# A change to a kernel

A Trainium2 kernel in Tile. Each change is traced through the code before it is run; then its result is given, and at the end why.

## The inputs

From the reference program:

~~~python
kernel_name = 'mk_flamingo_gated_d2_seqx_r8_d89b05'
~~~

The reference program's inputs, by name, type and shape:

~~~text
x: float32 [16, 64, 256]
ctx_2048: float32 [16, 64, 256]
mask_BxS2_ik0: int32 [16, 64]
g_xattn: float32 [2]
g_ffn: float32 [2]
L0_xattn_Wq: float32 [256, 256]
L0_xattn_bq: float32 [256]
L0_xattn_Wk: float32 [256, 256]
L0_xattn_bk: float32 [256]
L0_xattn_Wv: float32 [256, 256]
L0_xattn_bv: float32 [256]
L0_xattn_Wo: float32 [256, 256]
L0_xattn_bo: float32 [256]
L0_xattn_ln_gamma: float32 [256]
L0_xattn_ln_beta: float32 [256]
L0_xattn_residual_scale: float32 []
L0_ffn_rw1: float32 [256, 128]
L0_ffn_rw2: float32 [128, 8]
L0_ffn_w1: float32 [8, 256, 1024]
L0_ffn_b1: float32 [8, 1024]
L0_ffn_w2: float32 [8, 1024, 256]
L0_ffn_b2: float32 [8, 256]
L1_ffn_gate_weight: float32 [64, 256]
L1_ffn_inv_mapping: int32 [8, 8]
L1_ffn_mask_up_W: float32 [8, 256, 8]
L1_ffn_gate_W: float32 [8, 176, 256]
L1_ffn_gate_qa: float32 [8, 8, 8, 256]
L1_ffn_gate_qb: float32 [8, 8, 176, 8]
L1_ffn_gate_scale: float32 [8, 176]
L1_ffn_up_W: float32 [8, 176, 256]
L1_ffn_up_qa: float32 [8, 8, 8, 256]
L1_ffn_up_qb: float32 [8, 8, 176, 8]
L1_ffn_up_scale: float32 [8, 176]
L1_ffn_down_W: float32 [8, 256, 176]
L1_ffn_down_qa: float32 [8, 8, 8, 176]
L1_ffn_down_qb: float32 [8, 8, 256, 8]
L1_ffn_down_scale: float32 [8, 256]
L1_ffn_sh_gate_W: float32 [352, 256]
L1_ffn_sh_up_W: float32 [352, 256]
L1_ffn_sh_down_W: float32 [256, 352]
~~~

## The kernel

This version passes the check below. Parts that the changes do not touch are left out, as marked.

~~~python
from contextlib import ExitStack
import numpy as np
import concourse.bass as bass
import concourse.tile as tile
from concourse import mybir
from concourse.bass import ts
from concourse.masks import make_identity
from concourse._compat import with_exitstack
F32 = mybir.dt.float32
I32 = mybir.dt.int32
AF = mybir.ActivationFunctionType
ALU = mybir.AluOpType
AX = mybir.AxisListType
PSUM = bass.MemoryType.PSUM
DRAM = bass.MemoryType.DRAM
P = 128
B, S, H = 16, 64, 256
NT = B * S
NJ = NT // P
NB = NT // 512
NH, HD = 16, 16
HP = NH // 2
E0, I0 = 8, 1024
NM = I0 // P
E1, F1, K1, R1, I1 = 64, 8, 8, 8, 176
IC = I1 // 2
KR = K1 * R1
ISH = 352
SH = [(0, 128), (128, 128), (256, 96)]
LIM = 1.0e4
EPS = 1e-5
BIG = 3.0e38
INORDER = {mybir.EngineType.PE, mybir.EngineType.DVE, mybir.EngineType.Activation}
WA_G, WA_U, WA_A, WA_QG, WA_QU, WA_N = 0, 352, 704, 960, 1136, 1312
WD_D, WD_A, WD_N = 0, 512, 640
WS_N = 2 * I1 + H
I2 = I1 - P
IB = 64 + I2
X_G, X_U, X_B, X_A, X_H = 0, 128, 256, 368, 496
X_Q, X_QB, X_N = 992, 1120, 1232
D_1, D_A1, D_2, D_A2, D_N = 0, 256, 320, 576, 640
CAP = NT + P
FW = 4
XG = 10
EARLY = 3
HX = H + 1
class Plan:
    def __init__(self, short):
        self.short = short
        self.ntl = 20 if short else E0 + 2 * NT // P
        self.nfirst = 14 if short else E0 + NT // P
        self.more = self.ntl - E0
        self.groups = [(0, 2), (2, 4), (4, 6), (6, 8)] if short else [(0, 4), (4, 8)]
        self.tag = "s" if short else "g"
@with_exitstack
def flamingo(ctx: ExitStack, tc: tile.TileContext, a, out):
    nc = tc.nc
    flag = ctx.enter_context(tc.tile_pool(name="flag", bufs=1))
    wrong = flag.tile([P, 1], I32, tag="wrong", name="wrong")
    network(tc, a, out, Plan(True), wrong)
    again = nc.values_load(wrong[0:1, 0:1], min_val=0, max_val=1)
    with tc.If(again != 0):
        network(tc, a, out, Plan(False), None)
@with_exitstack
def network(ctx: ExitStack, tc: tile.TileContext, a, out, plan, wrong):
    nc = tc.nc
    v, g, s, pe = nc.vector, nc.gpsimd, nc.scalar, nc.tensor
    const = ctx.enter_context(tc.tile_pool(name="const", bufs=1))
    per = ctx.enter_context(tc.tile_pool(name="per", bufs=1))
    sm = ctx.enter_context(tc.tile_pool(name="sm", bufs=3))
    ps_mm = ctx.enter_context(tc.tile_pool(name="ps_mm", bufs=4, space=PSUM))
    ps_o = ctx.enter_context(tc.tile_pool(name="ps_o", bufs=2, space=PSUM))
    ps_x = ctx.enter_context(tc.tile_pool(name="ps_x", bufs=1, space=PSUM))
    def mm():
        return ps_mm.tile([P, 512], F32, tag="mm", name="mm")
    def po():
        return ps_o.tile([P, 512], F32, tag="po", name="po")
    rt = ctx.enter_context(tc.tile_pool(name="rt", bufs=1))
    dram = ctx.enter_context(tc.tile_pool(name="dram", bufs=1, space=DRAM))
    front = ctx.enter_context(ExitStack())
    x = [per.tile([P, H], F32, tag=f"x{j}", name=f"x{j}") for j in range(NJ)]
    wa = front.enter_context(tc.tile_pool(name="wa", bufs=1))
    ctxT = wa.tile([P, 2, NT], F32, tag="ctxT", name="ctxT")
    wts = {}
    def attention_weights(n, dma):
        wts[n] = t = wa.tile([P, 2, H], F32, tag=n, name=n)
        dma(t, a[n].rearrange("(k p) o -> p k o", p=P))
    def tokens(q, dma):
        for j in range(4 * q, 4 * q + 4):
            dma(x[j], a["x"][ts(j, P), :])
    def context(q):
        for k in range(2):
            nc.sync.dma_start(ctxT[:, k, ts(q, 512)], a["ctxT"][ts(k, P), ts(q, 512)])
    bqk = wa.tile([P, 4], F32, tag="bqk", name="bqk")
    bv = wa.tile([P, P], F32, tag="bv", name="bv")
# ... lines 96 to 106 left out
    ident = const.tile([P, P], F32, tag="ident", name="ident")
    make_identity(nc, ident)
    mhalf = const.tile([P, 1], F32, tag="mhalf", name="mhalf")
    g.memset(mhalf, -0.5)
    neg = const.tile([P, 1], F32, tag="neg", name="neg")
    g.memset(neg, -40000.0)
    ones = const.tile([P, P], F32, tag="ones", name="ones")
    g.memset(ones, 1.0)
    cst = const.tile([P, a["cst"].shape[1]], F32, tag="cst", name="cst")
    nc.sync.dma_start(cst, a["cst"])
    m8, rev8, iota, umask = cst[:, 0:8], cst[:, 8:16], cst[:, 16:17], cst[:, 17:81]
    m8q = const.tile([P, 8], F32, tag="m8q", name="m8q")
    v.tensor_scalar(m8q, m8, 0.25, None, ALU.mult)
    sc = const.tile([P, 5], F32, tag="sc", name="sc")
    nc.sync.dma_start(sc, a["scal"].to_broadcast([P, 5]))
    tg = const.tile([P, 4], F32, tag="tg", name="tg")
    s.activation(tg, sc[:, 1:5], AF.Tanh)
    tgx0, tgx1, tgf0, tgf1 = (tg[:, i : i + 1] for i in range(4))
    rs = const.tile([P, 1], F32, tag="rs", name="rs")
    v.tensor_scalar(rs, sc[:, 0:1], 0.0, 0.3, ALU.max, ALU.min)
    kept = tc.keep_in_program_order
    def rsqrt(t, n):
        y = sm.tile([P, n], F32, tag=f"ry{n}", name=f"ry{n}")
        half = sm.tile([P, n], F32, tag=f"rh{n}", name=f"rh{n}")
        v.tensor_scalar(y.bitcast(I32), t.bitcast(I32), -0.5, 1597463007.0, ALU.mult, ALU.add)
        v.tensor_scalar(half, t, -0.5, None, ALU.mult)
        for i in range(3):
            h = sm.tile([P, n], F32, tag=f"rt{n}", name=f"rt{n}")
# ... lines 135 to 140 left out
    def layernorm(dsts, srcs, local=False):
        for part in layernorm_parts(dsts, srcs, local):
            pass
    def layernorm_parts(dsts, srcs, local=False):
        n = len(srcs)
        mv = sm.tile([P, n, 2], F32, tag=f"mv{n}", name=f"mv{n}")
        rstd = sm.tile([P, n], F32, tag=f"rstd{n}", name=f"rstd{n}")
        for i, src in enumerate(srcs):
            st = sm.tile([P, 6], F32, tag="st", name="st")
            v.bn_stats(st, src)
            v.bn_aggr(mv[:, i, :], st)
        v.tensor_scalar(rstd, mv[:, :, 1], EPS, None, ALU.add)
        if local:
            rsqrt(rstd, n)
        else:
            g.tensor_tensor(rstd, rstd, mhalf.to_broadcast([P, n]), ALU.pow)
        yield
        for i, (dst, src) in enumerate(zip(dsts, srcs)):
            v.tensor_scalar(dst, src, mv[:, i, 0:1], rstd[:, i : i + 1], ALU.subtract, ALU.mult)
    def transposed(dst, tiles, keep=False):
        n = len(tiles)
        for c in range(2):
            p = mm()
            for i, t in enumerate(tiles):
                ins = pe.transpose(p[:, ts(i, P)], t[:, ts(c, P)], ident)
                if keep and c == i == 0:
                    kept(ins)
            s.copy(dst[:, c, :], p[:, : n * P])
    def store(j, src):
        nc.sync.dma_start(out[ts(j, P), :], src)
    xs = dram.tile([E0 * CAP + P, HX], F32, tag="xs", name="xs")
    ys = dram.tile([2 * NT + plan.ntl * P, H], F32, tag="ys", name="ys")
    rw1 = rt.tile([P, 2, P], F32, tag="rw1", name="rw1")
    nc.sync.dma_start(rw1, a["rw1"].rearrange("(k p) o -> p k o", p=P))
    rw2 = rt.tile([P, E0], F32, tag="rw2", name="rw2")
    nc.sync.dma_start(rw2, a["rw2"])
    tri = rt.tile([P, P], F32, tag="tri", name="tri")
    low = rt.tile([P, 2 * E0, 2 * E0], F32, tag="low", name="low")
    thr = rt.tile([P, 8], F32, tag="thr", name="thr")
    eidx = rt.tile([P, 2 * E0], F32, tag="eidx", name="eidx")
    erow = rt.tile([P, E0], F32, tag="erow", name="erow")
    til = rt.tile([P, plan.more], F32, tag="til", name="til")
    spare = rt.tile([P, plan.ntl], F32, tag="spare", name="spare")
    def router_constants():
        def count(t, pattern, base=0, up=0):
            g.iota(t, pattern, base=base, channel_multiplier=up, allow_small_or_imprecise_dtypes=True)
# ... lines 187 to 197 left out
    masks = rt.tile([P, NJ, 2, E0], F32, tag="masks", name="masks")
    lg = rt.tile([P, NJ, E0], F32, tag="lg", name="lg")
    top = rt.tile([P, NJ, 2], F32, tag="top", name="top")
    low1 = rt.tile([P, E0], F32, tag="low1", name="low1")
    upto = rt.tile([P, len(plan.groups), E0], F32, tag="upto", name="upto")
    puts = []
    mk = rt.tile([P, NJ, 2], F32, tag="mk", name="mk")
    own = rt.tile([P, len(plan.groups), 2, E0], F32, tag="own", name="own")
    bad = rt.tile([P, 1], F32, tag="bad", name="bad")
    srow = rt.tile([P, NJ, 2], I32, tag="srow", name="srow")
    fr = front.enter_context(tc.tile_pool(name="fr", bufs=1))
    xna = fr.tile([P, 2, NJ, HX], F32, tag="xna", name="xna")
    xn0 = [[xna[:, k, j] for j in range(NJ)] for k in range(2)]
    def router(q):
        j0, j1 = plan.groups[q]
        js, nj = slice(j0, j1), j1 - j0
        def t4(n, *shape):
            return fr.tile([P, *(shape or (nj, E0))], F32, tag=f"{n}{nj}", name=n)
        def col(t):
            return t.unsqueeze(2).to_broadcast([P, nj, E0])
        layernorm([t[:, :H] for t in xn0[0][js]], x[js], local=plan.short)
        yield
        xT = t4("rxT", 2, nj * P)
        transposed(xT, xn0[0][js])
        yield
        p = mm()[:, : nj * P]
# ... lines 224 to 230 left out
        px = ps_x.tile([P, 2, 512], F32, tag="px", name="px")
# ... lines 232 to 235 left out
        v.tensor_scalar(left, pl, -BIG, BIG, ALU.max, ALU.min)
        s.copy(lg[:, js], pl)
        rv = rev8.unsqueeze(1).to_broadcast([P, nj, E0])
        for k in range(2):
            m = top[:, js, k]
            v.tensor_reduce(m, left, AX.X, ALU.max)
            v.tensor_tensor(eq, left, col(m), ALU.is_equal)
            v.tensor_tensor(eq, eq, rv, ALU.mult)
            v.tensor_reduce(zz, eq, AX.X, ALU.max)
            mask = masks[:, js, k, :]
            v.tensor_tensor(mask, eq, col(zz), ALU.is_equal)
            if k == 0:
                v.copy_predicated(left, mask.bitcast(I32), low1.unsqueeze(1).to_broadcast([P, nj, E0]))
        m2 = t4("m2")
        v.tensor_tensor(m2, masks[:, js, 0, :], masks[:, js, 1, :], ALU.add)
        v.tensor_reduce(own[:, q], masks[:, js].rearrange("p j k e -> p k e j"), AX.X, ALU.add)
        yield
        pe.matmul(pk, tri, m2, start=True, stop=False)
# ... lines 254 to 259 left out
        ww = t4("ww", nj, 2, E0)
        v.tensor_tensor(ww, masks[:, js], at.unsqueeze(2).to_broadcast([P, nj, 2, E0]), ALU.mult)
        sf = t4("sf", nj, 2)
        v.tensor_reduce(sf, ww, AX.X, ALU.add)
        v.tensor_copy(srow[:, js], sf)
        v.tensor_tensor(upto[:, q], own[:, q, 0], own[:, q, 1], ALU.add)
        if q:
            v.tensor_tensor(upto[:, q], upto[:, q], upto[:, q - 1], ALU.add)
        def send(j, k):
            put = g.indirect_dma_start(
                out=xs,
                out_offset=bass.IndirectOffsetOnAxis(ap=srow[:, j, k : k + 1], axis=0),
                in_=xn0[k][j],
                in_offset=None,
            )
            if plan.short:
                kept(put)
            tc.declare_no_dep(put.ins, group="put" + plan.tag, reason="rows of their own")
            tc.add_to_no_dep_group("put" + plan.tag, put.ins)
# ... lines 279 to 282 left out
    def router_weights():
        d, z = fr.tile([P, NJ, E0], F32, tag="rd", name="rd"), fr.tile([P, NJ, 2], F32, tag="rz", name="rz")
        v.tensor_tensor(d, lg, top[:, :, 0].unsqueeze(2).to_broadcast([P, NJ, E0]), ALU.subtract)
        v.tensor_tensor(z, top, top[:, :, 0].unsqueeze(2).to_broadcast([P, NJ, 2]), ALU.subtract)
        s.activation(d, d, AF.Exp)
        s.activation(z, z, AF.Exp)
        zz = fr.tile([P, NJ], F32, tag="rzz", name="rzz")
        v.tensor_reduce(zz, d, AX.X, ALU.add)
        v.reciprocal(zz, zz)
        v.tensor_tensor(mk, z, zz.unsqueeze(2).to_broadcast([P, NJ, 2]), ALU.mult)
    tiles, later = {}, []
    mg = rt.tile([P, NJ, 2], F32, tag="mg", name="mg")
    if plan.short:
        perm = rt.tile([P, E0], I32, tag="perm", name="perm")
        prow = rt.tile([P, E0], I32, tag="prow", name="prow")
        eix = rt.tile([P, EARLY], I32, tag="eix", name="eix")
        turn8 = rt.tile([E0, E0], F32, tag="turn8", name="turn8")
        full = rt.tile([P, 1], F32, tag="full", name="full")
    def ranked():
        def t8(n, *shape):
            return fr.tile([P, *shape, E0], F32, tag=n, name=n)
# ... lines 304 to 321 left out
    with ExitStack() as st:
        wk = st.enter_context(tc.tile_pool(name="wk", bufs=2))
        tmp = st.enter_context(tc.tile_pool(name="tmp", bufs=2))
        rows = wa.tile([P, 3, H], F32, tag="rows", name="rows")
        for i in range(3):
            nc.sync.dma_start(rows[:, i, :], a["rows"][i : i + 1, :].to_broadcast([P, H]))
        mi = wa.tile([P, B], I32, tag="mi", name="mi")
        nc.sync.dma_start(mi, a["maskT"])
        mf = wa.tile([P, B], F32, tag="mf", name="mf")
        v.tensor_copy(mf, mi)
        att = wa.tile([P, B], F32, tag="att", name="att")
        v.tensor_scalar(att, mf, 0.5, None, ALU.is_gt)
        nb = wa.tile([P, B], F32, tag="nb", name="nb")
        v.tensor_scalar(nb, att, -1.0, 50.0, ALU.add, ALU.mult)
        zero = wa.tile([P, 4 * HX], F32, tag="zero", name="zero")
# ... lines 337 to 340 left out
        def zeros(n=None):
            for d, w in fills[:n]:
                kept(nc.sync.dma_start(d.rearrange("(p i) d -> p (i d)", p=P), zero[:, :w]))
            del fills[:n]
        def general():
            def clean(dst, src, n):
                fin = tmp.tile([P, 512], F32, tag="fin", name="fin")[:, :n]
                lo = tmp.tile([P, 512], F32, tag="lo", name="lo")[:, :n]
                hi = tmp.tile([P, 512], F32, tag="hi", name="hi")[:, :n]
                v.tensor_scalar(fin, src, 0.0, 0.0, ALU.mult, ALU.is_equal)
                v.tensor_scalar(lo, src, 0.0, -LIM, ALU.min, ALU.max)
                v.tensor_scalar(hi, src, 0.0, LIM, ALU.max, ALU.min)
                v.tensor_tensor(dst, lo, hi, ALU.add)
                v.copy_predicated(dst, fin.bitcast(I32), src)
            zeros()
            router_constants()
            for q in range(NB):
                js = range(4 * q, 4 * q + 4)
                tok = ts(q, 512)
                atT = wk.tile([P, 2, 512], F32, tag="atT", name="atT")
                for c in range(2):
                    clean(atT[:, c, :], ctxT[:, c, tok], 512)
                kT = wk.tile([P, 2, 512], F32, tag="kT", name="kT")
                for i in range(2):
# ... lines 365 to 367 left out
                    raw = tmp.tile([P, 512], F32, tag="raw", name="raw")
                    s.activation(raw, p, AF.Identity, bias=bqk[:, 2 + i : 3 + i])
                    clean(kT[:, i, :], raw, 512)
                V = wk.tile([P, 8, HP, 2, 17], F32, tag="V", name="V")
# ... lines 372 to 374 left out
                for u in range(2):
# ... lines 376 to 387 left out
                    raw = tmp.tile([P, 512], F32, tag="raw", name="raw")
# ... lines 389 to 391 left out
                    vc = tmp.tile([P, 512], F32, tag="vc", name="vc")
# ... lines 393 to 400 left out
                xns = [tmp.tile([P, H], F32, tag="xn", name="xn", bufs=4) for j in js]
                layernorm(xns, [x[j] for j in js])
                for xn in xns:
                    ht = wk.tile([P, H], F32, tag="ht", name="ht", bufs=4)
                    clean(ht, xn, H)
                    hts.append(ht)
                hT = wk.tile([P, 2, 512], F32, tag="hT", name="hT")
                transposed(hT, hts)
                qT = wk.tile([P, 2, 512], F32, tag="qT", name="qT")
                for i in range(2):
# ... lines 411 to 413 left out
                    raw = tmp.tile([P, 512], F32, tag="raw", name="raw")
                    s.activation(raw, p, AF.Identity, bias=bqk[:, i : i + 1])
                    clean(qT[:, i, :], raw, 512)
                def scores(jj):
                    qb = wk.tile([P, 2, HP, P], F32, tag="qb", name="qb")
                    for i, eng in ((0, v), (1, g)):
                        eng.tensor_tensor(
                            qb[:, i],
                            qT[:, i, ts(jj, P)].unsqueeze(1).to_broadcast([P, HP, P]),
                            m8q.unsqueeze(2).to_broadcast([P, HP, P]),
                            ALU.mult,
                        )
                    exs = []
                    for b2 in range(2):
                        bl = 2 * jj + b2
                        b = 8 * q + bl
                        p = mm()
                        for i in range(2):
                            pe.matmul(
                                p[64 * i : 64 * i + 64, :],
                                kT[:, i, ts(bl, S)],
                                qb[:, i, :, ts(b2, S)],
                                start=True,
                                stop=True,
                            )
                        hi = tmp.tile([P, 512], F32, tag="shi", name="shi")
                        lo = tmp.tile([P, 512], F32, tag="slo", name="slo")
                        v.tensor_scalar(hi, p, 0.0, 50.0, ALU.max, ALU.min)
                        v.tensor_scalar(lo, p, 0.0, -50.0, ALU.min, ALU.max)
                        g.tensor_tensor(hi, hi, lo, ALU.add)
                        ex = tmp.tile([P, HP, S], F32, tag="ex", name="ex", bufs=4)
                        s.activation(
                            ex.rearrange("p h q -> p (h q)"), hi, AF.Exp, bias=nb[:, b : b + 1], scale=att[:, b : b + 1]
                        )
                        exs.append(ex)
                    return exs
                def attend(jj, exs):
# ... lines 451 to 463 left out
                    z = sm.tile([P, NH], F32, tag="z", name="z")
                    z2 = sm.tile([P, NH], F32, tag="z2", name="z2")
# ... lines 466 to 470 left out
                    cx = tmp.tile([P, H], F32, tag="cx", name="cx")
# ... lines 472 to 477 left out
                    cxT = tmp.tile([P, 2, P], F32, tag="cxT", name="cxT")
# ... lines 479 to 482 left out
                    d0 = tmp.tile([P, H], F32, tag="d0", name="d0")
                    v.tensor_tensor(d0, pd[:, :H], rows[:, 0, :], ALU.add)
                    d1 = tmp.tile([P, H], F32, tag="d1", name="d1")
                    clean(d1, d0, H)
                    v.tensor_scalar(d1, d1, rs, None, ALU.mult)
                    d2 = tmp.tile([P, H], F32, tag="d2", name="d2")
# ... lines 489 to 491 left out
                    v.scalar_tensor_tensor(x[j], d2, tgx0, x[j], ALU.mult, ALU.add)
                exs = scores(0)
                for jj in range(4):
                    then = scores(jj + 1) if jj < 3 else None
                    attend(jj, exs)
                    exs = then
# ... lines 498 to 503 left out
        def short():
            tgg = wa.tile([P, H], F32, tag="tgg", name="tgg")
            v.tensor_scalar(tgg, rows[:, 1, :], tgx0, rs, ALU.mult, ALU.mult)
            tgb = wa.tile([P, H], F32, tag="tgb", name="tgb")
            v.tensor_scalar(tgb, rows[:, 2, :], tgx0, None, ALU.mult)
            rs2 = wa.tile([P, 1], F32, tag="rs2", name="rs2")
            v.tensor_tensor(rs2, rs, rs, ALU.mult)
            kq = wa.tile([P, 8], F32, tag="kq", name="kq")
            dmv = wa.tile([P, NJ, 2], F32, tag="dmv", name="dmv")
# ... lines 513 to 515 left out
            qp = spreads.enter_context(tc.tile_pool(name="qp", bufs=NB))
            qbs = [qp.tile([P, 2, HP, 512], F32, tag="qb", name="qb") for q in range(NB)]
            def projected(dst, w, src, b, n):
                for i in range(2):
                    p = mm()
                    for k in range(2):
                        pe.matmul(p, wts[w][:, k, ts(i, P)], src(k), start=k == 0, stop=k == 1)
                    s.activation(dst[:, i, :], p, AF.Identity, bias=bqk[:, b + i : b + i + 1])
                    junk = tmp.tile([P, 512], F32, tag="junk", name="junk")
                    s.activation(
                        junk, p, AF.Square, bias=bqk[:, b + i : b + i + 1], accum_out=kq[:, n + i : n + i + 1]
                    )
            def keys_of(q):
                kTs[q] = wk.tile([P, 2, 512], F32, tag="kT", name="kT")
                projected(kTs[q], "WkT", lambda k: ctxT[:, k, ts(q, 512)], 2, 4 * q)
            def values_of(q):
                V = Vs[q]
# ... lines 533 to 552 left out
            def normed_of(q):
                hs[q] = [wk.tile([P, H], F32, tag="h", name="h", bufs=8) for i in range(4)]
                layernorm(hs[q], x[4 * q : 4 * q + 4])
                for j in range(4 * q, 4 * q + 4):
                    g.tensor_tensor(x[j], x[j], tgb, ALU.add)
            def queries_of(q):
                hT = wk.tile([P, 2, 512], F32, tag="hT", name="hT")
                transposed(hT, hs[q])
                qTs[q] = wk.tile([P, 2, 512], F32, tag="qT", name="qT")
                projected(qTs[q], "WqT", lambda k: hT[:, k, :], 0, 4 * q + 2)
            exs, cxs, cts = {}, {}, {}
            att4 = wa.tile([P, B], F32, tag="att4", name="att4")
            v.tensor_scalar(att4, att, 0.25, None, ALU.mult)
            def spread(q):
                for h in range(HP):
                    r = ts(h, HD)
                    kept(nc.sync.dma_start(qbs[q][r, :, h, :], qTs[q][r, :, :]))
            def cleared(q):
                for i in range(2):
                    for h in range(0, HP, 2):
                        kept(
                            nc.sync.dma_start(
                                qbs[q][:, i, h : h + 2, :], zero[:, :1024].rearrange("p (h t) -> p h t", h=2)
                            )
                        )
            def scores(j):
                exs[j] = ex = tmp.tile([P, 2, 512], F32, tag="ex", name="ex", bufs=3)
                for b2 in range(2):
                    b = 2 * j + b2
                    p = mm()
                    for i in range(2):
                        pe.matmul(
                            p[64 * i : 64 * i + 64, :],
                            kTs[j // 4][:, i, ts(b % 8, S)],
                            qbs[j // 4][:, i, :, ts(b % 8, S)],
                            start=True,
                            stop=True,
                        )
                    s.activation(ex[:, b2, :], p, AF.Exp, bias=nb[:, b : b + 1], scale=att4[:, b : b + 1])
                v.tensor_scalar(ex, ex, 1.0 / e50, e50, ALU.max, ALU.min)
            def attend(j):
# ... lines 594 to 605 left out
                z = sm.tile([P, NH], F32, tag="z", name="z")
                v.reciprocal(z, pav[:, :, 16])
                cxs[j] = cx = tmp.tile([P, H], F32, tag="cx", name="cx")
# ... lines 609 to 614 left out
            def turned(j):
                cts[j] = cxT = tmp.tile([P, 2, P], F32, tag="cxT", name="cxT")
                p = mm()
                cx = cxs.pop(j)
                for c in range(2):
                    pe.transpose(p[:, ts(c, P)], cx[:, ts(c, P)], ident)
                s.copy(cxT.rearrange("p c t -> p (c t)"), p[:, :H])
            def result(j):
# ... lines 623 to 627 left out
                st6 = sm.tile([P, 6], F32, tag="st", name="st")
                v.bn_stats(st6, pd)
                v.bn_aggr(dmv[:, j, :], st6)
                r = sm.tile([P, 1], F32, tag="r", name="r")
                v.tensor_scalar(r, dmv[:, j, 1:2], rs2, EPS, ALU.mult, ALU.add)
                rsqrt(r, 1)
                d2 = tmp.tile([P, H], F32, tag="d2", name="d2")
                v.scalar_tensor_tensor(d2, pd, dmv[:, j, 0:1], tgg, ALU.subtract, ALU.mult)
                v.scalar_tensor_tensor(x[j], d2, r, x[j], ALU.mult, ALU.add)
            for q in range(NB):
                Vs[q] = V = wk.tile([P, 8, HP, 2, 17], F32, tag="V", name="V")
# ... lines 639 to 654 left out
            zeros()
            r = [router(i) for i in range(len(plan.groups))]
            def early():
                for t in range(EARLY):
                    tiles[t] = xg = rt.tile([P, HX], F32, tag=f"xg{t}", name=f"xg{t}")
                    kept(
                        g.indirect_dma_start(
                            out=xg,
                            out_offset=None,
                            in_=xs,
                            in_offset=bass.IndirectOffsetOnAxis(ap=eix[:, t : t + 1], axis=0),
                        )
                    )
            def send(n):
                for put, *jk in puts[:n]:
                    put(*jk)
                del puts[:n]
# ... lines 672 to 676 left out
            def go(pieces):
                for i in pieces:
                    if isinstance(i, tuple):
                        send(*i)
                    elif callable(i):
                        i()
                    else:
                        next(r[i])
            later.append(go)
            with tc.manual_schedule(engines={mybir.EngineType.PE}):
                for j in range(NJ + 2):
                    if j < NJ:
                        scores(j)
                    if j == NJ:
                        spreads.close()
# ... lines 692 to 699 left out
            okk = wa.tile([P, 8], F32, tag="okk", name="okk")
            v.tensor_scalar(okk, kq, 1.0e30, None, ALU.is_lt)
            okd = wa.tile([P, NJ], F32, tag="okd", name="okd")
# ... lines 703 to 711 left out
    if moe:
        st = moe
        fw = st.enter_context(tc.tile_pool(name="fw", bufs=FW, side="right", reuse_waits="tile"))
        wk = st.enter_context(tc.tile_pool(name="fk", bufs=1, side="right"))
        hp = st.enter_context(tc.tile_pool(name="fh", bufs=2, side="right"))
        tmp = st.enter_context(tc.tile_pool(name="ft", bufs=3, side="right"))
        def fk(n, *shape, dt=F32):
            return wk.tile([P, *shape], dt, tag=n, name=n)
# ... lines 720 to 722 left out
        def tables():
            pc = po()[:, : 4 * E0].rearrange("p (h k e) -> p h k e", h=2, e=E0)
            n = len(plan.groups)
            for q in range(n // 2):
                pe.matmul(pc[:, 0], ones, own[:, q], start=q == 0, stop=q == n // 2 - 1)
# ... lines 728 to 789 left out
            def col(k):
                return mk[:, :, k].unsqueeze(2).to_broadcast([P, NJ, E0])
# ... lines 792 to 803 left out
        def weights(t):
            if t < E0 and plan.short:
                e = bass.ds(nc.sync.value_load(perm[0:1, t : t + 1], min_val=0, max_val=E0 - 1), 1)
            elif t < E0:
                e = slice(t, t + 1)
            else:
                e = bass.ds(nc.sync.value_load(eti[0:1, t - E0 : t - E0 + 1], min_val=0, max_val=E0 - 1), 1)
            w1 = fw.tile([P, 2, I0], F32, tag="w1", name="w1")
            nc.sync.dma_start(w1, a["w1"].rearrange("e (k p) i -> e p k i", p=P)[e])
            b1 = fw.tile([P, NM], F32, tag="b1", name="b1")
            nc.sync.dma_start(b1, a["b1T"][:, e, :])
            w2 = fw.tile([P, NM, H], F32, tag="w2", name="w2")
            nc.sync.dma_start(w2, a["w2"].rearrange("e (m p) d -> e p m d", p=P)[e])
            packs[t] = w1, b1, w2
        def rows(t):
            xg = tmp.tile([P, HX], F32, tag="xg", name="xg", bufs=XG + 1)
            if t < E0 and plan.short:
                r = nc.sync.value_load(prow[0:1, t : t + 1], min_val=0, max_val=(E0 - 1) * CAP)
                nc.sync.dma_start(xg, xs[bass.ds(r, P), :])
            elif t < E0:
                nc.sync.dma_start(xg, xs[CAP * t : CAP * t + P, :])
            else:
                r = nc.sync.value_load(xrow[0:1, t - E0 : t - E0 + 1], min_val=0, max_val=E0 * CAP)
                nc.sync.dma_start(xg, xs[bass.ds(r, P), :])
            tiles[t] = xg
        def fetch(t):
            xg = tiles[t]
            to = tmp.tile([P, 1], F32, tag="to", name="to", bufs=8)
            v.tensor_scalar(to, xg[:, H:], 0.0, spare[:, t : t + 1], ALU.is_equal, ALU.mult)
            yrow = tmp.tile([P, 1], I32, tag="yrow", name="yrow", bufs=8)
            v.scalar_tensor_tensor(yrow, xg[:, H:], -1.0, to, ALU.add, ALU.add)
            p = mm()
            for c in range(2):
                pe.transpose(p[:, ts(c, P)], xg[:, ts(c, P)], ident)
            xt = tmp.tile([P, 2, P], F32, tag="xt", name="xt")
            v.tensor_copy(xt.rearrange("p c t -> p (c t)"), p[:, :H])
            tiles[t] = xt, yrow
        hts = {}
        def up(t):
            xt, (w1, b1, w2) = tiles[t][0], packs[t]
            hts[t] = ht = hp.tile([P, NM, P], F32, tag="ht", name="ht")
            for m4 in range(2):
                p = mm()
                for i in range(4):
                    m = 4 * m4 + i
                    for k in range(2):
                        pe.matmul(p[:, ts(i, P)], w1[:, k, ts(m, P)], xt[:, k, :], start=k == 0, stop=k == 1)
                for i in range(4):
                    m = 4 * m4 + i
                    s.activation(ht[:, m, :], p[:, ts(i, P)], AF.Gelu, bias=b1[:, m : m + 1])
                yield
        def down(t):
# ... lines 856 to 861 left out
            y = tmp.tile([P, H], F32, tag="y", name="y", bufs=5)
# ... lines 863 to 871 left out
        def constants(js):
            for j in js:
                p = mm()
                pe.transpose(p[: 2 * E0, :P], coef[:, j].rearrange("p k e -> p (k e)"), ident)
                cT = tmp.tile([2 * E0, P], F32, tag="cT", name="cT")
                s.copy(cT, p[: 2 * E0, :P])
                p = po()
                pe.matmul(p[:, :H], cT, cr, start=True, stop=True)
                v.scalar_tensor_tensor(x[j], p[:, :H], tgf0, x[j], ALU.mult, ALU.add)
        def own_rows():
            if plan.short:
                constant_rows()
                p = mm()
                pe.matmul(p[:E0, :H], turn8, cry, start=True, stop=True)
                s.copy(cr[:E0, :], p[:E0, :H])
        between = {
            3: [lambda: b2_loads()] if plan.short else [],
            7: [lambda: cleared_keys(0)],
            8: [lambda: cleared_keys(1)],
            9: [own_rows, lambda: constants(range(0, 4)), lambda: values(0)],
            10: [lambda: constants(range(4, 8)), lambda: keys(0)],
            plan.nfirst - 1: [lambda: outputs(0)],
        }
        cr = wk.tile([2 * E0, H], F32, tag="cr", name="cr")
        b2c = wk.tile([P, 2, 2 * E0], F32, tag="b2c", name="b2c")
        cry = wk.tile([E0, H], F32, tag="cry", name="cry")
        def b2_loads():
            kept(g.memset(b2c, 0.0))
            for k in range(2):
                kept(nc.sync.dma_start(b2c[:, k, E0:], a["b2T"][ts(k, P), :]))
        def constant_rows():
            p = mm()
            for k in range(2):
                pe.transpose(p[: 2 * E0, ts(k, P)], b2c[:, k, :], ident)
            s.copy(cr, p[: 2 * E0, :H])
        def both(work):
            for _ in work:
                pass
        def turn(t, work=None):
            fetch(t + 2)
            both(up(t + 1))
            if work:
                work()
            both(down(t))
            if t + XG < plan.ntl:
                rows(t + XG)
            if t + FW < plan.ntl:
                weights(t + FW)
            for f in between.get(t, ()):
                f()
# ... lines 922 to 972 left out
    ck = ctx.enter_context(tc.tile_pool(name="ck", bufs=2))
    ct = ctx.enter_context(tc.tile_pool(name="ct", bufs=2))
    gr = ctx.enter_context(tc.tile_pool(name="gr", bufs=1))
    future = umask.bitcast(I32).unsqueeze(1).to_broadcast([P, NH, S])
    vs, xns, exs = {}, {}, {}
    def values(q):
        vs[q] = t = ck.tile([P, 8, HP, 34], F32, tag="V", name="V", bufs=1)
        nc.sync.dma_start(t, a["v1"][:, ts(q, 8)])
    kb = ck.tile([P, 2, 8, 2 * P], F32, tag="kb", name="kb", bufs=1)
    def cleared_keys(c):
        kept(g.memset(kb[:, c], 0.0))
    def keys(j):
        for h in range(8):
            r = ts(h, HD)
            nc.sync.dma_start(
                kb[r, :, h, :],
                a["ctxT"].rearrange("(c p) t -> p c t", p=P)[r, :, j * P : (j + 2) * P],
            )
    yks = {}
    def outputs(q):
        for k in range(2):
            yks[q, k] = yk = ct.tile([P, 4, H], F32, tag=f"yk{k}", name=f"yk{k}", bufs=1)
            r = NT * k + 512 * q
            nc.sync.dma_start(yk, ys[r : r + 512, :].rearrange("(j p) d -> p j d", p=P))
    def normed(j, n=1):
        t = [ct.tile([P, H], F32, tag="xn", name="xn", bufs=5) for i in range(n)]
        xns.update(enumerate(t, j))
        return layernorm_parts(t, x[j : j + n])
    def attention_inputs(q):
        work = []
        for j in range(4 * q, 4 * q + 4):
            for k in range(2):
                ins = v.scalar_tensor_tensor(x[j], yks[q, k][:, j % 4, :], mg[:, j, k : k + 1], x[j], ALU.mult, ALU.add)
                if j > 3 and k == 0:
                    kept(ins)
            work.append(normed(j))
            next(work[-1])
            if len(work) > 1:
                next(work[-2], None)
        next(work[-1], None)
    def turned(j, dst):
        p = mm()
        xn = xns.pop(j)
        for c in range(2):
            pe.transpose(p[:, ts(c, P)], xn[:, ts(c, P)], ident)
        s.copy(dst, p[:, :H].rearrange("p (c t) -> p c t", c=2))
    qTs, eTs, pas = {}, {}, {}
    def queries(j):
        qTs[j] = qT = ct.tile([P, 2, P], F32, tag="qT", name="qT", bufs=3)
        turned(j, qT)
    def scores(j):
        qT = qTs.pop(j)
        p = ps_x.tile([P, 2, 512], F32, tag="px", name="px")
        for c in range(2):
            for b2 in range(2):
                o = P * (j % 2) + S * b2
                pe.matmul(
                    p[64 * b2 : 64 * b2 + 64, c, :],
                    qT[:, c, ts(b2, S)],
                    kb[:, c, :, o : o + S],
                    start=True,
                    stop=True,
                )
        pv = p.rearrange("p c (h k) -> p (c h) k", k=S)
        v.copy_predicated(pv, future, neg.unsqueeze(1).to_broadcast([P, NH, S]))
        mx = sm.tile([P, NH], F32, tag="mx", name="mx")
        v.tensor_reduce(mx, pv, AX.X, ALU.max)
        exs[j] = ex = ct.tile([P, NH, S], F32, tag="ex", name="ex", bufs=3)
        v.tensor_tensor(ex, pv, mx.unsqueeze(2).to_broadcast([P, NH, S]), ALU.subtract)
    def weighted(j):
        s.activation(exs[j], exs[j], AF.Exp, scale=0.25)
    def folded(j, c):
        p = mm()
        for h in range(4):
            o = 8 * c + 2 * h
            pe.transpose(p[:, ts(h, P)], exs[j][:, o : o + 2, :].rearrange("p h k -> p (h k)"), ident)
        eTs[j, c] = eT = ct.tile([P, 4, P], F32, tag="eT", name="eT")
        s.copy(eT.rearrange("p h q -> p (h q)"), p)
    def attend(j, c):
# ... lines 1052 to 1067 left out
        z = sm.tile([P, NH], F32, tag="z", name="z")
        v.reciprocal(z, pav[:, :, 16])
        cx = ct.tile([P, H], F32, tag="cx", name="cx")
# ... lines 1071 to 1079 left out
    gw = gr.tile([P, 2, E1], F32, tag="gw", name="gw")
    shg = gr.tile([P, 2, ISH], F32, tag="shg", name="shg")
    shu = gr.tile([P, 2, ISH], F32, tag="shu", name="shu")
    shd = gr.tile([P, 3, H], F32, tag="shd", name="shd")
    ii = gr.tile([E1, E1], I32, tag="ii", name="ii")
    inv = gr.tile([E1, E1], F32, tag="inv", name="inv")
    neg64 = gr.tile([E1, E1], F32, tag="neg64", name="neg64")
    slot = gr.tile([E1, E1], F32, tag="slot", name="slot")
    def gate_loads():
        kept(nc.sync.dma_start(gw, a["gwT"].rearrange("(k p) e -> p k e", p=P)))
        kept(nc.sync.dma_start(shg, a["shgT"].rearrange("(k p) i -> p k i", p=P)))
        kept(nc.sync.dma_start(shu, a["shuT"].rearrange("(k p) i -> p k i", p=P)))
        for n, (i0, w) in enumerate(SH):
            kept(nc.sync.dma_start(shd[:w, n, :], a["shdT"][i0 : i0 + w, :]))
        kept(nc.sync.dma_start(ii, a["inv"].to_broadcast([E1, E1])))
        kept(v.tensor_copy(inv, ii))
        v.tensor_scalar(neg64, inv, 0.0, float(E1), ALU.is_lt, ALU.mult)
        v.tensor_tensor(inv, inv, neg64, ALU.add)
        v.tensor_scalar(inv, inv, 0.0, float(E1 - 1), ALU.max, ALU.min)
        v.tensor_scalar(slot, inv, iota[:E1, :], None, ALU.is_equal)
    xT, sT, scl = {}, {}, {}
    sTd = [dram.tile([E1, 512], F32, tag=f"sTd{q}", name=f"sTd{q}") for q in range(NB)]
    pls = {}
    def gate_inputs(j):
        q, i = divmod(j, 4)
        if i == 0:
            xT[q] = gr.tile([P, 2, 512], F32, tag=f"xT{q}", name=f"xT{q}")
        turned(j, xT[q][:, :, ts(i, P)])
    def logits(j):
        q, i = divmod(j, 4)
        if i == 0:
            pls[q] = po()
        for k in range(2):
            pe.matmul(pls[q][:, ts(i, E1)], xT[q][:, k, ts(i, P)], gw[:, k, :], start=k == 0, stop=k == 1)
    def gate(q):
        def big(n, w=E1):
            return gr.tile([P, 4, w], F32, tag=n, name=n)
        def col(t, w, k):
            return t.unsqueeze(2).to_broadcast([P, w, k])
        plv = pls[q][:, : 4 * E1].rearrange("p (j e) -> p j e", e=E1)
        z = sm.tile([P, 4], F32, tag="z4", name="z4")
# ... lines 1121 to 1130 left out
        for i in range(4):
            top = sm.tile([P, 8], F32, tag="top", name="top")
# ... lines 1133 to 1140 left out
        wT = gr.tile([E1, 512], F32, tag="wT", name="wT", bufs=1)
# ... lines 1142 to 1150 left out
        sl = gr.tile([P, 4 * F1], F32, tag=f"scl{q}", name=f"scl{q}")
# ... lines 1152 to 1157 left out
        z = sm.tile([P, 4 * F1], F32, tag="z32", name="z32")
        v.tensor_reduce(z, sk, AX.X, ALU.max)
        v.tensor_tensor(sk, sk, col(z, 4 * F1, K1), ALU.subtract)
        s.activation(so, so, AF.Exp)
        yield
        v.tensor_reduce(z, sk, AX.X, ALU.add)
        v.reciprocal(z, z)
        v.tensor_tensor(sk, sk, col(z, 4 * F1, K1), ALU.mult)
        yield
        p = mm()
        for i in range(4):
            pe.transpose(p[:E1, ts(i, P)], so[:, i, :], ident)
        t = gr.tile([P, 512], F32, tag=f"sT{q}", name=f"sT{q}")
# ... lines 1171 to 1176 left out
    if moe:
# ... lines 1178 to 1180 left out
        with tc.manual_schedule(engines=INORDER):
            turn(t - 2)
            turn(t - 1, lambda: attention_inputs(0))
            u = up(t + 1)
            next(u)
            queries(0)
            next(u)
            queries(1)
            fetch(t + 2)
            scores(0)
            d = down(t)
            next(d)
            weighted(0)
            both(d)
            scores(1)
            keys(2)
            fetch(t + 3)
            queries(2)
            folded(0, 0)
            u = up(t + 2)
            next(u)
            weighted(1)
            attend(0, 0)
            folded(0, 1)
            next(u)
            scores(2)
            attend(0, 1)
            queries(3)
            d = down(t + 1)
            next(d)
            folded(1, 0)
            weighted(2)
            both(d)
            scores(3)
            attend(1, 0)
            folded(1, 1)
            u = up(t + 3)
            next(u)
            weighted(3)
            attend(1, 1)
            folded(2, 0)
# ... lines 1222 to 1242 left out
    with ExitStack() as st:
        wk = st.enter_context(tc.tile_pool(name="gk", bufs=1, side="right", reuse_waits="tile"))
        wp = st.enter_context(tc.tile_pool(name="gw", bufs=3, side="right", reuse_waits="tile"))
        hp = st.enter_context(tc.tile_pool(name="gh", bufs=5, side="right", reuse_waits="tile"))
        steps = [(q, f) for q in range(NB) for f in range(F1)]
        acc = [wk.tile([P, H], F32, tag=f"acc{j}", name=f"acc{j}") for j in range(NJ)]
        wxs = [wk.tile([P, X_N], F32, tag=f"wx{i}", name=f"wx{i}") for i in range(3)]
# ... lines 1250 to 1253 left out
        def weights(n):
            q, f = steps[n]
            wx = wxs[n % 3]
            src = a["wx"][f]
            dst = wx[:, : 2 * X_H].rearrange("p (k c) -> p k c", k=2)
            for at, o, ob in ((WA_G, X_G, X_B), (WA_U, X_U, X_B + 64)):
                t = src[:, at : at + 2 * I1].rearrange("p (k i) -> p k i", k=2)
                nc.sync.dma_start(dst[:, :, o : o + P], t[:, :, :P])
                nc.sync.dma_start(dst[:, :, ob : ob + I2], t[:, :, P:])
            nc.sync.dma_start(dst[:, :, X_A:], src[:, WA_A:WA_QG].rearrange("p (k i) -> p k i", k=2))
            for h, at, ob in ((slice(0, KR), WA_QG, X_QB), (slice(KR, P), WA_QU, X_QB + 64)):
                nc.sync.dma_start(wx[h, X_Q:X_QB], src[h, at : at + P])
                nc.sync.dma_start(wx[:, ob : ob + I2], src[:, at + P : at + I1])
            wd = wp.tile([P, D_N], F32, tag="wd", name="wd", bufs=5)
            src = a["wd"][f]
            for o, at, w in ((0, WD_D, H), (D_A1, WD_A, KR)):
                nc.sync.dma_start(wd[:IC, o : o + w], src[:, at : at + w])
                nc.sync.dma_start(wd[IC:, o : o + w], src[: P - IC, at + w : at + 2 * w])
                nc.sync.dma_start(wd[64:IB, D_2 + o : D_2 + o + w], src[P - IC :, at + w : at + 2 * w])
            nc.sync.dma_start(wd[:KR, D_2:D_A2], a["wb"][f, :, :H])
            wm = wp.tile([P, P], F32, tag="wm", name="wm")
            for c in range(2):
                nc.sync.dma_start(wm[E1 * c : E1 * c + E1], a["wb"][f, :, H + c * P : H + c * P + P])
            ws = wp.tile([P, WS_N], F32, tag="ws", name="ws")
            nc.sync.dma_start(ws, a["ws"][f : f + 1, :].to_broadcast([P, WS_N]))
            for h, o in ((slice(0, KR), 0), (slice(KR, P), I1)):
                g.tensor_tensor(wx[h, X_Q:X_QB], wx[h, X_Q:X_QB], ws[h, o : o + P], ALU.mult)
                ob = X_QB + 64 * (o > 0)
                g.tensor_tensor(wx[:, ob : ob + I2], wx[:, ob : ob + I2], ws[:, o + P : o + I1], ALU.mult)
            g.tensor_tensor(wd[:KR, D_2:D_A2], wd[:KR, D_2:D_A2], ws[:KR, 2 * I1 :], ALU.mult)
            packs[n] = wx, wd, wm
        def shared(q):
            sh = wk.tile([P, 3, 512], F32, tag="sh", name="sh")
            for n, (i0, w) in enumerate(SH):
                pg, pu = mm(), mm()
                for p, wt in ((pg, shg), (pu, shu)):
                    for k in range(2):
                        pe.matmul(p[:w, :], wt[:, k, i0 : i0 + w], xT[q][:, k, :], start=k == 0, stop=k == 1)
                    if n == 2 and p is pg:
                        s.activation(sh[:w, n, :], pg[:w, :], AF.Silu)
                        yield
# ... lines 1295 to 1305 left out
        def factors(n):
            q, f = steps[n]
            wrs[n] = wr = hp.tile([P, 512], F32, tag="wr", name="wr")
            for i in range(2):
                nc.sync.dma_start(
                    wr[KR * i : KR * i + KR],
                    sTd[q][K1 * f : K1 * f + K1, :].unsqueeze(1).to_broadcast([K1, R1, 512]),
                )
        def inputs(n):
            q, f = steps[n]
            wm = packs[n][2]
            xes[n] = xe = hp.tile([P, 2, 512], F32, tag="xe", name="xe", bufs=2)
            p = ps_x.tile([P, 2, 512], F32, tag="px", name="px")
            for c in range(2):
                h = slice(E1 * c, E1 * c + E1)
                ins = pe.matmul(p[:, c, :], wm[h, :], sT[q][h, :], start=True, stop=True)
                if q * F1 != n:
                    kept(ins)
            v.tensor_tensor(xe, p, xT[q], ALU.add)
        def up(n):
            wx, wd, wm = packs[n]
            wr, xe = wrs[n], xes.pop(n)
            def part(p, o, w):
                for k in range(2):
                    pe.matmul(p[:w], wx[:, k * X_H + o : k * X_H + o + w], xe[:, k, :], start=k == 0, stop=False)
            pa = mm()
            for k in range(2):
                o = k * X_H + X_A
                pe.matmul(pa, wx[:, o : o + P], xe[:, k, :], start=k == 0, stop=k == 1)
            aw = hp.tile([P, 512], F32, tag="aw", name="aw", bufs=2)
            v.tensor_tensor(aw, pa, wr, ALU.mult)
            pg, pu, pb = mm(), mm(), mm()
            part(pg, X_G, P)
            part(pu, X_U, P)
            part(pb, X_B, IB)
            for p, h in ((pg, slice(0, KR)), (pu, slice(KR, P))):
                kept(pe.matmul(p, wx[h, X_Q:X_QB], aw[h, :], start=False, stop=True))
            if n + 1 < len(steps) and steps[n + 1][0] == steps[n][0]:
                inputs(n + 1)
            kept(pe.matmul(pb[:IB], wx[:, X_QB:], aw, start=False, stop=True))
            h1s[n] = h1 = hp.tile([P, 512], F32, tag="h1", name="h1")
            d2s[n] = d2 = hp.tile([P, 512], F32, tag="d2", name="d2")
            s.activation(h1, pg, AF.Silu)
            v.tensor_tensor(h1, pu, h1, ALU.mult)
            s.activation(d2[64:IB], pb[:I2], AF.Silu)
            v.tensor_tensor(d2[64:IB], pb[64:IB], d2[64:IB], ALU.mult)
        def low(ns):
            p = mm()
            for i, n in enumerate(ns):
                wd = packs[n][1]
                kept(pe.matmul(p[KR * i : KR * i + KR], wd[:, D_A1:D_2], h1s[n], start=True, stop=False))
            for i, n in enumerate(ns):
                wd, d = packs[n][1], d2s[n][64:IB, :]
                kept(pe.matmul(p[KR * i : KR * i + KR], wd[64:IB, D_A2:], d, start=False, stop=True))
            for i, n in enumerate(ns):
                h = slice(KR * i, KR * i + KR)
                v.tensor_tensor(d2s[n][:KR], p[h], wrs.pop(n)[h], ALU.mult)
        def down(n):
            q, f = steps[n]
            wd = packs.pop(n)[1]
            h1, d2 = h1s.pop(n), d2s.pop(n)
            for i in range(4):
# ... lines 1368 to 1370 left out
                pe.matmul(p[:, :H], d2[:IB, ts(i, P)], wd[:IB, D_2:D_A2], start=False, stop=True)
                o = i * F1 + f
                v.scalar_tensor_tensor(acc[j], p[:, :H], scl[q][:, o : o + 1], acc[j], ALU.mult, ALU.add)
                if f == F1 - 1:
                    v.scalar_tensor_tensor(x[j], acc[j], tgf1, x[j], ALU.mult, ALU.add)
                    store(j, x[j])
        gate1 = gate(1)
        def attention(j):
            for c in range(2):
                folded(j, c)
            for c in range(2):
                attend(j, c)
        def router_inputs():
            for j in range(4, 8):
                gate_inputs(j)
            for j in range(4, 8):
                logits(j)
        between = {
            0: [lambda: attention_inputs(1)],
            1: [lambda: queries(4), lambda: queries(5), lambda: scores(4), lambda: weighted(4)],
            2: [lambda: scores(5), lambda: weighted(5), lambda: keys(6), lambda: queries(6)],
            3: [lambda: attention(4), lambda: scores(6), lambda: weighted(6), lambda: queries(7)],
            4: [lambda: attention(5), lambda: scores(7), lambda: weighted(7)],
            5: [lambda: attention(6), lambda: attention(7)],
            6: [router_inputs, lambda: next(gate1)],
            7: [lambda: next(gate1)],
        }
        weights(0)
        outputs(1)
        keys(4)
        values(1)
        with tc.manual_schedule(engines=INORDER):
            gate0, sh0 = gate(0), shared(0)
            next(gate0)
            next(sh0)
            next(sh0)
            next(gate0)
            next(sh0)
            next(gate0)
            next(sh0)
            next(sh0)
            next(gate0)
            next(gate0)
            factors(0)
            next(sh0)
            next(sh0)
            inputs(0)
            for _ in sh0:
                pass
        weights(1)
        for n, (q, f) in enumerate(steps):
            if n + 2 < len(steps):
                weights(n + 2)
            if n == F1:
                with tc.manual_schedule(engines={mybir.EngineType.PE}):
                    sh1 = shared(1)
                    next(sh1)
                    next(gate1)
                    next(gate1)
                    for _ in range(3):
                        next(sh1)
                    next(gate1)
                    for _ in sh1:
                        pass
                    factors(n)
                    inputs(n)
            if n + 1 < len(steps) and n + 1 != F1:
                factors(n + 1)
            up(n)
            if n == 2:
                low((0, 1))
            if n > 1:
                down(n - 2)
            if f % 2 and n > 1:
                low((n - 1, n))
            for fn in between.get(n, ()):
                fn()
        for n in range(len(steps) - 2, len(steps)):
            down(n)
def _arrays(i):
    perm = np.array([(2 * hp + q) * HD + d for q in range(2) for hp in range(HP) for d in range(HD)])
    tok = np.ascontiguousarray
    ctx = i["ctx_2048"]
# ... lines 1454 to 1485 left out
    r["shgT"], r["shuT"], r["shdT"] = j["sh_gate_W"].T, j["sh_up_W"].T, j["sh_down_W"].T
    rep = np.zeros((F1, K1, F1, 2, K1, R1), f4)
    for f in range(F1):
        for k in range(K1):
            rep[f, k, f, :, k, :] = 1
    r["rep"] = rep.reshape(E1, F1, 2 * KR)
    def halves(t):
        n = t.shape[1]
        return t.transpose(0, 2, 1).reshape(F1, 2, P, n).transpose(0, 2, 1, 3).reshape(F1, P, 2 * n)
    wx = np.zeros((F1, P, WA_N), f4)
    wx[:, :, WA_G:WA_U] = halves(j["gate_W"])
    wx[:, :, WA_U:WA_A] = halves(j["up_W"])
    qa = np.concatenate([j[n].reshape(F1, KR, H) for n in ("gate_qa", "up_qa")], 1)
    wx[:, :, WA_A:WA_QG] = halves(qa)
    wx[:, :KR, WA_QG:WA_QU] = j["gate_qb"].transpose(0, 1, 3, 2).reshape(F1, KR, I1)
    wx[:, KR:, WA_QU:WA_N] = j["up_qb"].transpose(0, 1, 3, 2).reshape(F1, KR, I1)
    r["wx"] = wx
    wd = np.zeros((F1, IC, WD_N), f4)
    for n, at, w in (("down_W", WD_D, H), ("down_qa", WD_A, KR)):
        t = j[n].reshape(F1, w, 2, IC).transpose(0, 3, 2, 1)
        wd[:, :, at : at + 2 * w] = t.reshape(F1, IC, 2 * w)
    r["wd"] = wd
    wb = np.zeros((F1, KR, 2 * H), f4)
    wb[:, :, :H] = j["down_qb"].transpose(0, 1, 3, 2).reshape(F1, KR, H)
    for f in range(F1):
        wb[f, f * K1 : (f + 1) * K1, H:] = j["mask_up_W"][f].T
    r["wb"] = wb
    r["ws"] = np.concatenate([j[n + "_scale"] for n in ("gate", "up", "down")], 1)
    return {n: tok(t) for n, t in r.items()}
def kernel(**inputs):
# ... lines 1516 to 1520 left out
    aps = {
        n: nc.dram_tensor(f"in_{n}_dram", t.shape, mybir.dt.from_np(t.dtype), kind="ExternalInput").ap()
        for n, t in given.items()
    }
    out = nc.dram_tensor("out_0_dram", (NT, H), F32, kind="ExternalOutput").ap()
# ... lines 1526 to 1530 left out
~~~

## The check

Each version is built for the chip and then run in the instruction-level simulator with its race detector on. The run must end, and the outputs must be finite and agree with the reference within bounds. A version can fail by a data race, a semaphore race, a deadlock, NaN or inf, wrong values, a read of memory that it has not written, or a refusal by the build. The simulator fills memory that was never written with NaN and refuses most reads of bytes that still belong to an earlier tile. Tile gives a tile its slot at its first write; tiles of one tag take their slots in the order in which the code first writes them, while other ready work may be reordered; a deadlock over slots is found when the kernel is built. The race detector takes semaphore waits and drains, with what follows from them, as order. Queue order serves between TensorE's matmuls and transposes, except in the row-tile case below; on another engine it does not order a compute instruction's write after an earlier compute instruction's read, whatever the distance. It also counts as data races, when nothing orders them, two engines on one PSUM bank and 32-partition quadrant, reads included; two matmuls from different row tiles of one tiling mode into one bank and quadrant; and two Pool instructions in which different Q7 cores both read or both write the same 16 partitions, the cores being counted from each operand's start partition. A wait on an engine's compute instruction covers its earlier compute instructions. Most reads of SBUF or PSUM bytes last written under another tensor's name are refused, padding included.

## Change 1, to the kernel above

~~~diff
--- before.py
+++ after.py
@@ -998,9 +998,9 @@
         t = [ct.tile([P, H], F32, tag="xn", name="xn", bufs=5) for i in range(n)]
         xns.update(enumerate(t, j))
         return layernorm_parts(t, x[j : j + n])
-    def attention_inputs(q):
+    def attention_inputs(q, js=range(4)):
         work = []
-        for j in range(4 * q, 4 * q + 4):
+        for j in (4 * q + i for i in js):
             for k in range(2):
                 ins = v.scalar_tensor_tensor(x[j], yks[q, k][:, j % 4, :], mg[:, j, k : k + 1], x[j], ALU.mult, ALU.add)
                 if j > 3 and k == 0:
@@ -1386,8 +1386,8 @@
             for j in range(4, 8):
                 logits(j)
         between = {
-            0: [lambda: attention_inputs(1)],
-            1: [lambda: queries(4), lambda: queries(5), lambda: scores(4), lambda: weighted(4)],
+            0: [lambda: attention_inputs(1, range(2))],
+            1: [lambda: attention_inputs(1, range(2, 4)), lambda: queries(4), lambda: queries(5), lambda: scores(4), lambda: weighted(4)],
             2: [lambda: scores(5), lambda: weighted(5), lambda: keys(6), lambda: queries(6)],
             3: [lambda: attention(4), lambda: scores(6), lambda: weighted(6), lambda: queries(7)],
             4: [lambda: attention(5), lambda: scores(7), lambda: weighted(7)],
@@ -1419,6 +1419,8 @@
                 pass
         weights(1)
         for n, (q, f) in enumerate(steps):
+            if n + 1 < len(steps) and n not in (F1 - 1, F1):
+                factors(n + 1)
             if n + 2 < len(steps):
                 weights(n + 2)
             if n == F1:
@@ -1434,7 +1436,7 @@
                         pass
                     factors(n)
                     inputs(n)
-            if n + 1 < len(steps) and n + 1 != F1:
+            if n == F1:
                 factors(n + 1)
             up(n)
             if n == 2:
~~~

### Trace

1. The diff, hunk by hunk.
 - `attention_inputs(q, js=range(4))`: index j now comes from `4 * q + i for i in js`. It touches x[j], yks[q, k], mg, xn (ct, bufs=5), st/mv1/rstd1 (sm, bufs=3).
 - `between`: entry 0 does js 0..1, and entry 1 does js 2..3 before `queries(4)`.
 - Loop head: `factors(n + 1)` moves ahead of `weights(n + 2)` for n outside (7, 8). It touches wr (hp "gh", bufs=5), sTd and the SP queue.
 - Later `factors(n + 1)`: only at n == 8.

2. Index values. The untouched call `attention_inputs(0)` gives j = 0, 1, 2, 3. The split calls give 4, 5 and then 6, 7. The generator expression is consumed inside the call, so q is fixed. No tile is missed or updated twice: each x[j] gets k=0 and k=1 once. `yks[1, k][:, j % 4, :]` reads columns 0, 1 and then 2, 3.

3. Do the layernorm generators all finish? First call: `next(w4)`; then `next(w5)`, `next(w4, None)`; then `next(w5, None)`. Second call: `next(w6)`; `next(w7)`, `next(w6, None)`; `next(w7, None)`. The part after `yield` writes the xn tile. With n=1 each generator has exactly one yield, so all four xn tiles are written. The former sequence ran w5's second part after w6's first; now it runs sooner, with fewer mv1/rstd1 tiles live (two at most, three slots).

4. Who reads xn or x[6], x[7] between the two halves? After entry 0 of n=0 come, at n=1, `factors(2)`, `weights(3)` and `up(1)`, with `inputs(2)` inside it. These use wx, wm, wr, xe, xT[0], sT[0]. None reads x[4..7] or xn. `queries(4)` follows the second half in entry 1, and `queries(6)` comes at n=2, so `xns.pop(6)` finds its tile. `down(0)` first runs at n=2 and touches acc[0..3] for q=0.

5. Could yk be overwritten before its columns 2, 3 are read one step later? Its tags have bufs=1, but `outputs(1)` is the last call of `outputs` in the printed lines, issued before the loop. Nothing takes the slot again.

6. xn slots. First writes stay in order 4, 5, 6, 7, and any later xn tile can only come after entry 1. attend is partly left out; whatever it allocates begins with `attention(4)` at n=3, after `queries(4..6)` have popped theirs. Four live tiles fit in five slots, and the order of first writes within the tag is unchanged, so no new slot wait arises.

7. `kept(ins)` on x[6] and x[7] now stands after up(1). The kept PE matmuls of up(1) need wx, aw and h-side tiles, none produced by the x[6] update. Can a cycle form through the px slot? `inputs(2)` takes px and its `v.tensor_tensor(xe, p, xT[q], ALU.add)` needs only xT[0]. `scores(4)` takes px afterwards, as before. No edge points backwards.

8. factors schedule. factors(0) precedes the loop. Head calls: n=0 → 1, n=1 → 2, ..., n=6 → 7. At n=7 there is none. At n=8 the block runs factors(8), and `if n == F1` then runs factors(9). n=9 → 10, ..., n=14 → 15; n=15 is stopped by the length test. Each of 0..15 appears once, before its up.

9. wr slots. factors(m) reuses the slot of wr(m-5). m=5 is issued at n=4 and needs wr(0), last read in `low((0, 1))` at n=2. m=6 at n=5 needs wr(1), same low. m=7 at n=6 needs wr(2), read in low((2,3)) at n=3. m=8 at n=8 needs wr(3); m=15 at n=14 needs wr(10), read in low((10,11)) at n=11. Every release is written earlier in the program.

10. Does the SP reorder block weights? factors(n+1) waits for sTd and an old wr slot; neither depends on weights(n+2). For example factors(2) at n=1 stands before weights(3), and its two DMAs read sTd[0], produced by gate(0), which is driven before the loop. weights(3) needs wxs[0], last read in up(0). No loop exists.

11. sTd ordering. The gate tail is partly left out, but gate1's last step still runs in the n=8 block before factors(8). No head call with n+1 ≥ 8 occurs before n=9. The Trainium skill states a DMA reading earlier DMA output needs the completion semaphore, not queue order; the tile dependency on sTd supplies that wait, at either position.

12. Operands, engines, shapes and footprint are unchanged; no Pool instruction gains a new operand. The riskiest new access is the delayed read of yks and write of xn 6 and 7. It is closed by entry 1 listing `attention_inputs(1, range(2, 4))` ahead of every queries call. The forecast is a pass, with small doubt left for scheduling under kept order.

Verdict before the run: it passes the check (chance of passing: 92 in 100).

### Result

The version passed the check. It also gave the right result on a Trainium2 chip.

## Why change 1 passed

A near version produced NaN or inf:

~~~text
NonfiniteError: sTd1_1910 has 32768 nan elements, 100%
~~~

From that version to this one:

~~~diff
--- before.py
+++ after.py
@@ -1420,5 +1420,5 @@
         weights(1)
         for n, (q, f) in enumerate(steps):
-            if n + 1 < len(steps) and n + 1 != F1:
+            if n + 1 < len(steps) and n not in (F1 - 1, F1):
                 factors(n + 1)
             if n + 2 < len(steps):
@@ -1437,4 +1437,6 @@
                     factors(n)
                     inputs(n)
+            if n == F1:
+                factors(n + 1)
             up(n)
             if n == 2:
~~~

The place that could break is n == 8. `gate1` gets two `next` calls from `between` entries 6 and 7, and three more inside the `if n == F1` block, followed by `factors(n)`. For q = 0 the block before the loop reaches `factors(0)` after the same five steps of `gate0`. The store into `sTd[1]` is in left-out lines of `gate`, so its place among the last steps is inferred.

The near version's head test, `n + 1 != F1`, excludes only n = 7. At n = 8 it calls `factors(9)` before that block, and `factors(9)` reads `sTd[q]` with q = 1. The message reports `sTd1_1910` with 32768 NaN elements, 100%: all the elements that the DMA in `factors(9)` reads, so none of those had been written. Dependencies follow the order in which the code issues accesses, so a read issued before the only write gets no wait for it. The code and the message together show this rule.

The passing version excludes n = 8 with `n not in (F1 - 1, F1)` and calls `factors(n + 1)` under `if n == F1:` after the block. The other head calls are safe: n = 0 to 6 read `sTd[0]`, filled before the loop, and n = 9 to 14 come after the block.

The trace in hindsight. Step 11 decided it, on step 8's count: no head call with n + 1 ≥ 8 comes before n = 9, and `factors(9)` follows the block.

Step 3 is false in "fewer mv1/rstd1 tiles live": old and new order both peak at two of three slots.

Step 11's "at either position" holds for the calls that this version moves, but not for every head call: at the head of n = 8, `factors(9)` would precede the write and get no wait, as the near run shows.

Step 12 named `yks` and xn as riskiest, whereas the message points at `sTd[1]`. Steps 6 and 11 rested on left-out lines of `attend` and `gate`. The pass settles those doubts for this program, and the chip's right result supports it.

To carry over. When a reader call is hoisted to the head of a loop, check each trip on which the buffer's only writer runs inside that same trip, here n == F1, and confirm that no hoisted read of the next index is issued before it.
